# A change to a kernel

A Trainium2 kernel in raw Bass. Each change is traced through the code before it is run; then its result is given, and at the end why.

## The inputs

From the reference program:

~~~python
kernel_name = 'mk_dlrm_tower_d1_rec_r8_a581c6'
~~~

The reference program's inputs, by name, type and shape:

~~~text
r_dense_features: float32 [2048, 128]
ids: int32 [2048, 26]
tbl_0: float32 [1250, 128]
tbl_1: float32 [125000, 128]
tbl_2: float32 [12500, 128]
tbl_3: float32 [1250, 128]
tbl_4: float32 [1000, 128]
tbl_5: float32 [1250, 128]
tbl_6: float32 [1250, 128]
tbl_7: float32 [12500, 128]
tbl_8: float32 [1250, 128]
tbl_9: float32 [1000, 128]
tbl_10: float32 [1250, 128]
tbl_11: float32 [1000, 128]
tbl_12: float32 [1000, 128]
tbl_13: float32 [12500, 128]
tbl_14: float32 [1000, 128]
tbl_15: float32 [1250, 128]
tbl_16: float32 [1250, 128]
tbl_17: float32 [12500, 128]
tbl_18: float32 [12500, 128]
tbl_19: float32 [1250, 128]
tbl_20: float32 [1000, 128]
tbl_21: float32 [1000, 128]
tbl_22: float32 [1250, 128]
tbl_23: float32 [12500, 128]
tbl_24: float32 [12500, 128]
tbl_25: float32 [1000, 128]
W_top1: float32 [607, 512]
b_top1: float32 [512]
W_top2: float32 [512, 256]
b_top2: float32 [256]
W_top3: float32 [256, 1]
~~~

## The kernel

This version passes the check below. Parts that the changes do not touch are left out, as marked.

~~~python
from contextlib import ExitStack
import concourse.bass as bass
from concourse import mybir
BATCH, DIM = 2048, 128
ROWS = (1250, 125000, 12500, 1250, 1000, 1250, 1250, 12500, 1250, 1000, 1250, 1000, 1000, 12500, 1000, 1250,
        1250, 12500, 12500, 1250, 1000, 1000, 1250, 12500, 12500, 1000)
FIELDS = len(ROWS)
SHORT, LONG = 1000, 1250
LONGS = [f for f in range(FIELDS) if ROWS[f] == LONG][:1]
ONE_HOT = [f for f in range(FIELDS) if ROWS[f] == SHORT] + LONGS
GATHERED = [f for f in range(FIELDS) if f not in ONE_HOT]
PART_ROWS = 125
EVEN_ROWS = PART_ROWS // 16 * 16
VECTORS = FIELDS + 1
DENSE = VECTORS - 1
PAIRS = VECTORS * (VECTORS - 1) // 2
DELTAS = VECTORS // 2
TILE = 128
TILES = 2
CHUNK = TILES * TILE
CHUNKS = BATCH // CHUNK
ALL_TILES = CHUNKS * TILES
LAST = CHUNKS - 1
BANK = 512
QUADS = 4
STRIP = 32
PRODUCT_ROWS = STRIP * (QUADS - 1) + VECTORS
CHUNK_GROUPS = CHUNK // QUADS
STEP_GROUPS = 16
TILE_STEPS = TILE // QUADS // STEP_GROUPS
CHUNK_STEPS = TILES * TILE_STEPS
VISITS = 2
VISIT_GROUPS = STEP_GROUPS // VISITS
BATCH_SIZES = (4, 4, 4, 4, 1)
TILE_ROWS = len(GATHERED)
TILE_BATCHES = len(BATCH_SIZES)
assert sum(BATCH_SIZES) == TILE_ROWS
CHUNK_BATCHES = TILES * TILE_BATCHES
RING = TILES * TILE_ROWS
TILE_SLOTS = 3
PAIR = BANK // CHUNK
HOT = len(ONE_HOT)
HOT_PAIRS = -(-HOT // PAIR)
WIDTHS = [min(PAIR, HOT - PAIR * j) for j in range(HOT_PAIRS)]
PARTS = [ROWS[ONE_HOT[PAIR * j]] // PART_ROWS for j in range(HOT_PAIRS)]
FIRST_PART = [sum(WIDTHS[n] * PARTS[n] for n in range(j)) for j in range(HOT_PAIRS + 1)]
FIRST_MASK = [sum(PARTS[:j]) for j in range(HOT_PAIRS + 1)]
MASKS = FIRST_MASK[-1]
COPIED_PARTS = 2 * BANK // DIM
MASK_RING = 8
ID_RING = 5
BANKS = 4
assert CHUNK_STEPS == BANKS
KINDS = [ROWS[SHORT_] // PART_ROWS for SHORT_ in (ONE_HOT[0], ONE_HOT[-1])]
HIDDEN1, HIDDEN2 = 512, 256
PAIR_TILES = 3
PAIR_ROWS = PAIRS // PAIR_TILES
KTILES = PAIR_TILES + 1
MTILES1, MTILES2 = HIDDEN1 // 128, HIDDEN2 // 128
HALVES = 2
HALF = CHUNK // HALVES
HALF_GROUPS = CHUNK_GROUPS // HALVES
Y_ROWS = STRIP + 1
WRAP = VECTORS + DELTAS - 1
SLOT = QUADS * CHUNK_GROUPS
SLOTS = VECTORS * WRAP + (VECTORS + 1) * (VECTORS - 1) + 1
FIRST_SLOT = VECTORS * (WRAP - DELTAS)
QUAD_DMAS = 3
SCRATCH_DMAS = QUAD_DMAS * QUADS
def tile_batch(b):
    first = sum(BATCH_SIZES[:b])
    return range(first, first + BATCH_SIZES[b])
def batch_of_row(g):
    tile, v = divmod(g, TILE_ROWS)
    return tile * TILE_BATCHES + max(b for b in range(TILE_BATCHES) if tile_batch(b)[0] <= v)
def part_of(h, k):
    j, m = divmod(h, PAIR)
    return FIRST_PART[j] + m * PARTS[j] + k
def build(nc, dense, ids, ids_of_field, tables, w1, b1, w2, b2, w3, out):
    fp32, fp32r, int32 = mybir.dt.float32, mybir.dt.float32r, mybir.dt.int32
    ALU, ACT = mybir.AluOpType, mybir.ActivationFunctionType
    scratch = [nc.dram_tensor(f"scratch{n}", (SLOTS, QUADS, CHUNK_GROUPS), fp32, kind="Internal").ap()
               for n in range(2)]
    with ExitStack() as ctx:
        def sb(name, shape, dt=fp32):
            return ctx.enter_context(nc.sbuf_tensor(name, shape, dt))
        def ps(name, shape):
            return ctx.enter_context(nc.psum_tensor(name, shape, fp32))
        def sem(name):
            return ctx.enter_context(nc.semaphore(name))
        identity = sb("identity", [128, 128])
        row_of_int = sb("row_of_int", [128, sum(KINDS)], int32)
        ids_sb = sb("ids_sb", [TILE, ALL_TILES, FIELDS], int32)
        hot_ids = sb("hot_ids", [128, ID_RING, PAIR * CHUNK], int32)
        masks = sb("masks", [PART_ROWS, MASK_RING, PAIR * CHUNK], fp32r)
        high = sb("high", [PART_ROWS, FIRST_PART[-1], DIM], fp32r)
        low = sb("low", [PART_ROWS, FIRST_PART[-1], DIM], fp32r)
        rows = sb("rows", [TILE, RING, DIM])
        vectors = sb("vectors", [DIM, TILE_SLOTS * TILE, VECTORS])
        products = sb("products", [128, VECTORS, CHUNK_GROUPS])
        dense_sb = sb("dense_sb", [DIM, 2, CHUNK])
        features = sb("features", [128, KTILES, CHUNK])
        w1_sb = sb("w1_sb", [128, KTILES, HIDDEN1])
# ... lines 104 to 111 left out
                 (products[:, :, :].rearrange("p x g -> p (x g)"), (2,)),
                 (w2_sb[:, :, :].rearrange("p k n -> p (k n)"), (3,)),
                 (w1_sb[:, :, :].rearrange("p k n -> p (k n)"), (4, 5)),
                 (features[:, :, :].rearrange("p k n -> p (k n)"), (6,)),
                 (hidden1[:, :, :].rearrange("p k n -> p (k n)"), (7,)))
        def stage(h):
            for place, hs in spare:
                if h in hs:
                    at = sum(PARTS[before // PAIR] for before in hs[:hs.index(h)]) * DIM
                    return place[:, at:at + PARTS[h // PAIR] * DIM].rearrange("p (k d) -> p k d", d=DIM)
        moved = ps("moved", [128, BANK])
        banks = ps("banks", [128, BANKS, BANK])
        mlp = ps("mlp", [128, 2, BANK])
        copied = mlp[:, :, :].rearrange("p a b -> p (a b)").rearrange("p (k d) -> p k d", d=DIM)
        row_of = ps("row_of", [128, BANK])
        ids_loaded = [sem(f"ids_loaded{n}") for n in range(2)]
        hot_ids_loaded = [sem(f"hot_ids_loaded{n}") for n in range(ID_RING)]
        dense_loaded = [sem(f"dense_loaded{n}") for n in range(2)]
        table_loaded = [sem(f"table_loaded{n}") for n in range(HOT)]
        weights_loaded = sem("weights_loaded")
        constants_made = sem("constants_made")
        rows_loaded = [sem(f"rows_loaded{b}") for b in range(CHUNK_BATCHES)]
        rows_numbered = sem("rows_numbered")
        high_made = sem("high_made")
        table_copied = sem("table_copied")
        low_made = sem("low_made")
# ... lines 138 to 144 left out
        batch_kept = sem("batch_kept")
        step_ready = sem("step_ready")
        step_kept = sem("step_kept")
# ... lines 148 to 154 left out
        second_kept = sem("second_kept")
# ... lines 156 to 158 left out
        WEIGHTS = 7
        CONSTANTS = 4
        def of_tile(t):
            return t % TILE_SLOTS * TILE
        def of_chunk(c, v, count):
            first, second = of_tile(TILES * c), of_tile(TILES * c + 1)
            whole = vectors[:, first:first + 1, v:v + 1]
            return bass.AP(whole.tensor, whole.offset,
                           [list(whole.ap[0]), [1, count], [(second - first) * VECTORS, TILES], [VECTORS, TILE]])
        def write_quad(engine, c, q, written, half=None):
            groups = slice(0, CHUNK_GROUPS) if half is None else groups_of(half)
            at = q * CHUNK_GROUPS if half is None else half * HALF + q * HALF_GROUPS
# ... lines 171 to 181 left out
        def groups_of(half):
            return slice(half * HALF_GROUPS, (half + 1) * HALF_GROUPS)
        def samples_of(half):
            return slice(half * HALF, (half + 1) * HALF)
        block = ctx.enter_context(nc.Block())
        @block.sync
        def _(sp):
            def load_ids(n, tiles):
                sp.dma_start(ids_sb[:, tiles, :],
                             ids[tiles.start * TILE:tiles.stop * TILE, :].rearrange("(t p) f -> p t f", p=TILE))\
                    .then_inc(ids_loaded[n], 16)
            def load_table(h):
                table, parts = tables[ONE_HOT[h]], PARTS[h // PAIR]
                for p in (slice(0, EVEN_ROWS), slice(EVEN_ROWS, PART_ROWS)):
                    sp.dma_start(stage(h)[p, :, :],
                                 table[p.start * parts:p.stop * parts, :].rearrange("(p k) d -> p k d", k=parts))\
                        .then_inc(table_loaded[h], 16)
            def load_hot_ids(c, j):
                n = c * HOT_PAIRS + j
                if c >= CHUNKS:
                    return
                if n >= ID_RING:
                    c_, j_ = divmod(n - ID_RING, HOT_PAIRS)
                    sp.wait_ge(mask_made, c_ * MASKS + FIRST_MASK[j_ + 1])
                first, size = j * PAIR * CHUNK, WIDTHS[j] * CHUNK
                sp.dma_start(hot_ids[:, n % ID_RING, 0:size],
                             ids_of_field[c:c + 1, first:first + size].broadcast_to([128, size])).then_inc(hot_ids_loaded[n % ID_RING], 16)
            def load_dense(c):
                if c >= CHUNKS:
                    return
                if c >= 2:
                    sp.wait_ge(dense_kept, c - 1)
                sp.dma_start(dense_sb[:, c % 2, :], dense[c * DIM:(c + 1) * DIM, :]).then_inc(dense_loaded[c % 2], 16)
            def write_products(c):
                sp.wait_ge(step_kept, (c + 1) * CHUNK_STEPS)
                if c >= 2:
                    sp.wait_ge(pairs_loaded, 16 * (c - 1))
                for q in range(QUADS):
                    write_quad(sp, c, q, scratch_written)
            def load_pairs(c):
                sp.wait_ge(scratch_written, 16 * SCRATCH_DMAS * (c + 1))
                if c:
                    sp.wait_ge(first_ready, MTILES1 * c)
                sp.dma_start(features[0:PAIR_ROWS, 0:PAIR_TILES, :],
                             scratch[c % 2][FIRST_SLOT:FIRST_SLOT + PAIRS, :, :]
                             .rearrange("(k p) q g -> p k (q g)", p=PAIR_ROWS)).then_inc(pairs_loaded, 16)
            def store_y(c):
                if c < 0:
                    return
                sp.wait_ge(y_kept, c + 1)
                for half in range(HALVES):
                    first = c * CHUNK + half * HALF
                    sp.dma_start(out[first:first + HALF, :].rearrange("b o -> o b"),
                                 hidden2[half * STRIP:half * STRIP + 1, 1, 0:HALF]).then_inc(out_written, 16)
            def write_last(half):
                sp.wait_ge(step_kept, LAST * CHUNK_STEPS + (half + 1) * TILE_STEPS)
                if half == 0:
                    sp.wait_ge(pairs_loaded, 16 * (LAST - 1))
                for q in range(QUADS if half == 0 else QUADS // 2):
                    write_quad(sp, LAST, q, scratch_written, half)
            def load_last(half):
                if half:
                    sp.wait_ge(scratch_written, 16 * (SCRATCH_DMAS * (LAST + 2) - QUADS // 2 * QUAD_DMAS))
                    sp.wait_ge(last_written, 16 * QUADS // 2 * QUAD_DMAS)
                else:
                    sp.wait_ge(scratch_written, 16 * SCRATCH_DMAS * (LAST + 1))
                    sp.wait_ge(first_ready, MTILES1 * LAST)
                sp.dma_start(features[0:PAIR_ROWS, 0:PAIR_TILES, samples_of(half)],
                             scratch[LAST % 2][FIRST_SLOT:FIRST_SLOT + PAIRS, :, :]
                             .rearrange("(k p) q g -> p k (q g)", p=PAIR_ROWS)[:, :, samples_of(half)])\
                    .then_inc(half_loaded[half], 16)
            def store_last(half):
                first = LAST * CHUNK + half * HALF
                sp.wait_ge(y_kept, LAST + half + 1)
                sp.dma_start(out[first:first + HALF, :].rearrange("b o -> o b"),
                             hidden2[0:1, 1, samples_of(half)]).then_inc(out_written, 16)
# ... lines 258 to 268 left out
            load_hot_ids(0, 3)
            load_table(7)
            load_table(8)
            load_hot_ids(0, 4)
            load_dense(0)
            load_ids(1, slice(TILES, ALL_TILES))
            for j in range(HOT_PAIRS):
                load_hot_ids(1, j)
            load_dense(1)
            sp.wait_ge(low_made, HOT)
            sp.wait_ge(mask_used, MASKS + 1)
            for into, source in (
                (w1_sb[0:PAIR_ROWS, 0:PAIR_TILES, :], w1[0:PAIRS, :].rearrange("(k p) n -> p k n", p=PAIR_ROWS)),
# ... lines 282 to 289 left out
            def chunk(i):
                write_products(i - 1)
                load_pairs(i - 1)
                load_hot_ids(i + 1, 0)
                load_hot_ids(i + 1, 1)
                load_dense(i + 1)
                store_y(i - 2)
                load_hot_ids(i + 1, 2)
                load_hot_ids(i + 1, 3)
                load_hot_ids(i + 1, 4)
# ... lines 300 to 307 left out
            store_last(1)
            sp.wait_ge(out_written, 16 * HALVES * CHUNKS)
        @block.gpsimd
        def _(pool):
            nc.gpsimd.memset(identity[:, :], 0.0).then_inc(constants_made, 1)
            for n, parts in enumerate(KINDS):
                first = sum(KINDS[:n])
                nc.gpsimd.iota(row_of_int[:, first:first + parts], pattern=[[1, parts]], base=0,
                               channel_multiplier=parts)\
                    .then_inc(constants_made, 1)
            pool.wait_ge(constants_made, CONSTANTS - 1)
            nc.gpsimd.affine_select(out=identity[:, :], in_=identity[:, :], compare_op=ALU.not_equal, fill=1.0,
                                    base=0, pattern=[[-1, 128]], channel_multiplier=1).then_inc(constants_made, 1)
            def gather(tile, b):
                last = tile * TILE_ROWS + tile_batch(b)[-1]
                if last >= RING:
                    pool.wait_ge(batch_ready, batch_of_row(last - RING) + 1)
                for v in tile_batch(b):
                    f = GATHERED[v]
                    pool.indirect_dma_start(
                        rows[:, (tile * TILE_ROWS + v) % RING, :], None, tables[f][:, :],
                        bass.IndirectOffsetOnAxis(ap=ids_sb[:, tile, f:f + 1], axis=0),
                    ).then_inc(rows_loaded[tile % TILES * TILE_BATCHES + b], 16)
            for tile in range(ALL_TILES):
                if tile == 0:
                    pool.wait_ge(ids_loaded[0], 16)
                if tile == TILES:
                    pool.wait_ge(ids_loaded[1], 16)
                for b in range(TILE_BATCHES):
                    gather(tile, b)
        @block.tensor
        def _(pe):
            def turn(t, b):
                if t >= ALL_TILES:
                    return
                n = t * TILE_BATCHES + b
                batch = tile_batch(b)
                pe.wait_ge(rows_loaded[t % TILES * TILE_BATCHES + b], (t // TILES + 1) * 16 * len(batch))
                if n:
                    pe.wait_ge(batch_kept, n)
                for m, v in enumerate(batch):
                    last = nc.tensor.transpose(moved[:, m * TILE:(m + 1) * TILE],
                                               rows[:, (t * TILE_ROWS + v) % RING, :], identity[:, :])
                last.then_inc(batch_ready, 1)
            def look_up(c, j, ks=None):
                ks = ks or range(PARTS[j])
                if c == 0:
                    pe.wait_ge(low_made, PAIR * j + WIDTHS[j])
                elif j < BANKS and ks[0] == 0:
                    pe.wait_ge(step_kept, (c - 1) * CHUNK_STEPS + j + 1)
                if j >= BANKS and ks[0] == 0:
                    pe.wait_ge(pair_kept, c * HOT_PAIRS + j - BANKS + 1)
                for k in ks:
                    mask = c * MASKS + FIRST_MASK[j] + k
                    pe.wait_ge(mask_made, mask + 1)
                    for m in range(WIDTHS[j]):
                        for part in (high, low):
                            last = nc.tensor.matmul(banks[:, j % BANKS, m * CHUNK:(m + 1) * CHUNK], part[:, part_of(j * PAIR + m, k), :],
                                                    masks[:, mask % MASK_RING, m * CHUNK:(m + 1) * CHUNK],
                                                    start=(part is high and m == 0 and k == 0),
                                                    stop=(part is low and m == WIDTHS[j] - 1 and k == PARTS[j] - 1))
                    last.then_inc(mask_used, 1)
            def multiply(c, s, visits=range(VISITS)):
                for visit in visits:
                    multiply_part(c, s, visit)
            def multiply_part(c, s, visit):
                if s == 0 and visit == 0:
                    pe.wait_ge(batch_kept, c * CHUNK_BATCHES + TILE_BATCHES)
                    pe.wait_ge(pair_kept, (c + 1) * HOT_PAIRS)
                    pe.wait_ge(dense_placed, c + 1)
                if s == TILE_STEPS and visit == 0:
                    pe.wait_ge(batch_kept, (c + 1) * CHUNK_BATCHES)
                t, of_step = divmod(s, TILE_STEPS)
                for g in range(visit * VISIT_GROUPS, (visit + 1) * VISIT_GROUPS):
                    at = of_tile(c * TILES + t) + (of_step * STEP_GROUPS + g) * QUADS
                    for q in range(QUADS):
                        one = vectors[:, at + q, :]
                        to = q * STRIP
                        last = nc.tensor.matmul(banks[to:to + VECTORS, s, g * VECTORS:(g + 1) * VECTORS],
                                                one, one, start=True, stop=True, tile_position=(0, to))
                if visit == VISITS - 1:
                    last.then_inc(step_ready, 1)
            def first_layer(c, m):
                if c < 0:
                    return
                if m == 0:
# ... lines 394 to 397 left out
                    else:
                        pe.wait_ge(second_kept, MTILES2 * c)
                        pe.wait_ge(y_kept, c)
                if m >= 2:
                    pe.wait_ge(first_kept, MTILES1 * c + m - 1)
                for k in range(KTILES):
                    height = PAIR_ROWS if k < PAIR_TILES else DIM
                    last = nc.tensor.matmul(mlp[:, m % 2, 0:CHUNK], w1_sb[0:height, k, m * 128:(m + 1) * 128],
                                            features[0:height, k, :], start=(k == 0), stop=(k == KTILES - 1))
                last.then_inc(first_ready, 1)
            def second_layer(c, m, ks=range(MTILES1)):
                if c < 0:
                    return
                if m == 0:
                    pe.wait_ge(first_kept, MTILES1 * (c + 1))
                for k in ks:
                    last = nc.tensor.matmul(mlp[:, m, 0:CHUNK], w2_sb[:, k, m * 128:(m + 1) * 128], hidden1[:, k, :],
                                            start=(k == 0), stop=(k == MTILES1 - 1))
                if MTILES1 - 1 in ks:
                    last.then_inc(second_ready, 1)
            def last_layer(c):
                if c < 0:
                    return
                for m in range(MTILES2):
                    pe.wait_ge(second_kept, MTILES2 * c + m + 1)
                    for half in range(HALVES):
                        to = half * STRIP
                        last = nc.tensor.matmul(mlp[to:to + 1, 0, 0:HALF], w3_sb[:, m:m + 1],
                                                hidden2[:, m, :].rearrange("d (q g) -> d q g", q=QUADS)[:, :, groups_of(half)],
                                                start=(m == 0), stop=(m == MTILES2 - 1),
                                                tile_position=(0, to))
                last.then_inc(y_ready, 1)
            def first_of_half(half, m, ks):
                place = banks[:, m % 2, 0:HALF] if half == 0 else \
                    (mlp[:, 0, 0:HALF], mlp[:, 1, 0:HALF], row_of[:, 0:HALF], banks[:, 0, 0:HALF])[m]
                if half == 0 and m == 0:
                    pe.wait_ge(half_loaded[0], 16)
                    pe.wait_ge(dense_kept, CHUNKS)
                    pe.wait_ge(step_kept, LAST * CHUNK_STEPS + TILE_STEPS)
                if half == 0 and m >= 2:
                    pe.wait_ge(first_kept, MTILES1 * LAST + m - 1)
                if half and m == 0:
                    pe.wait_ge(y_kept, LAST)
                if half and m == 2:
                    pe.wait_ge(mask_made, CHUNKS * MASKS)
                if half and PAIR_TILES not in ks:
                    pe.wait_ge(half_loaded[1], 16)
# ... lines 445 to 449 left out
                if PAIR_TILES - 1 in ks:
                    last.then_inc(first_ready, 1)
            def second_of_half(half):
                firsts = MTILES1 * (LAST + half)
                pe.wait_ge(step_kept, CHUNKS * CHUNK_STEPS)
                if half:
                    pe.wait_ge(second_kept, MTILES2 * CHUNKS)
                for k in range(MTILES1):
                    pe.wait_ge(first_kept, firsts + k + 1)
# ... lines 459 to 464 left out
            def last_of_half(half):
                if half:
                    pe.wait_ge(y_kept, CHUNKS)
                pe.wait_ge(second_kept, MTILES2 * (CHUNKS + half))
                for m in range(MTILES2):
                    last = nc.tensor.matmul(moved[0:1, 0:HALF], w3_sb[:, m:m + 1],
                                            hidden2[:, m, samples_of(half)],
                                            start=(m == 0), stop=(m == MTILES2 - 1))
                last.then_inc(y_ready, 1)
# ... lines 474 to 518 left out
            def second_chunk():
                turn(2, 0)
                look_up(1, 1)
                turn(2, 1)
                look_up(1, 2)
                turn(2, 2)
                look_up(1, 3)
                turn(2, 3)
                look_up(1, 4)
                turn(2, 4)
                end_of_chunk(1)
# ... lines 530 to 574 left out
        def _(dve):
            def split(h):
                dve.wait_ge(high_made, h + 1)
                dve.wait_ge(table_copied, h + 1)
                for first, last, whole in ((0, COPIED_PARTS, copied), (COPIED_PARTS, PARTS[h // PAIR], stage(h))):
                    if first < last:
                        p = slice(part_of(h, first), part_of(h, last))
                        done = nc.vector.tensor_tensor(low[:, p, :], whole[0:PART_ROWS, first:last, :],
                                                       high[:, p, :].bitcast(fp32), ALU.subtract)
                done.then_inc(low_made, 1)
            def make_masks(c, j, ks=None):
                n = c * HOT_PAIRS + j
                dve.wait_ge(hot_ids_loaded[n % ID_RING], 16 * (n // ID_RING + 1))
                for k in ks or range(PARTS[j]):
                    mask = c * MASKS + FIRST_MASK[j] + k
                    if mask >= MASK_RING:
                        dve.wait_ge(mask_used, mask + 1 - MASK_RING)
                    row = sum(KINDS[:KINDS.index(PARTS[j])]) + k
                    size = WIDTHS[j] * CHUNK
                    nc.vector.tensor_tensor(masks[:, mask % MASK_RING, 0:size],
                                            hot_ids[0:PART_ROWS, n % ID_RING, 0:size],
                                            row_of[0:PART_ROWS, row:row + 1].broadcast_to([PART_ROWS, size]),
                                            ALU.is_equal).then_inc(mask_made, 1)
            def place_dense(c):
                if c >= 1:
                    dve.wait_ge(step_ready, (TILES * c - 1) * TILE_STEPS)
                dve.wait_ge(dense_loaded[c % 2], 16 * (c // 2 + 1))
                nc.vector.tensor_copy(of_chunk(c, DENSE, 1),
                                      dense_sb[:, c % 2, :].rearrange("d (v t s) -> d v t s", v=1, t=TILES))\
                    .then_inc(dense_placed, 1)
            def keep_step(c, s):
                first = s * STEP_GROUPS
                dve.wait_ge(step_ready, c * CHUNK_STEPS + s + 1)
                nc.vector.tensor_copy(
                    products[0:PRODUCT_ROWS, ::-1, first:first + STEP_GROUPS].rearrange("p x g -> p g x"),
                    banks[0:PRODUCT_ROWS, s, 0:STEP_GROUPS * VECTORS]
                    .rearrange("p (g x) -> p g x", g=STEP_GROUPS)).then_inc(step_kept, 1)
            def keep_second():
                dve.wait_ge(second_ready, MTILES2 * LAST)
                dve.wait_ge(out_written, 16 * HALVES * (LAST - 1))
                nc.vector.tensor_scalar(hidden2[:, 1, :], mlp[:, 1, 0:CHUNK], b2_sb[:, 1:2], 0.0,
                                        ALU.add, ALU.max).then_inc(second_kept, 1)
            def keep_y():
                dve.wait_ge(y_ready, LAST)
                nc.vector.tensor_copy(
                    hidden2[0:Y_ROWS, 1, 0:HALF].rearrange("o (g q) -> o q g", q=QUADS),
                    mlp[0:Y_ROWS, 0, 0:HALF].rearrange("o (q g) -> o q g", q=QUADS)).then_inc(y_kept, 1)
            def first_of_half(m):
                dve.wait_ge(first_ready, MTILES1 * LAST + m + 1)
                nc.vector.tensor_scalar(hidden1[:, m, samples_of(0)], banks[:, m % 2, 0:HALF], b1_sb[:, m:m + 1], 0.0,
                                        ALU.add, ALU.max).then_inc(first_kept, 1)
            def end():
                keep_second()
# ... lines 628 to 633 left out
                for m in range(MTILES2):
                    if m == MTILES2 - 1:
                        dve.wait_ge(out_written, 16 * HALVES * LAST)
                    dve.wait_ge(second_ready, MTILES2 * LAST + m + 1)
                    nc.vector.tensor_scalar(hidden2[:, m, samples_of(0)], banks[:, MTILES2 + m, 0:HALF],
                                            b2_sb[:, m:m + 1], 0.0, ALU.add, ALU.max).then_inc(second_kept, 1)
                dve.wait_ge(y_ready, CHUNKS)
                nc.vector.tensor_copy(
                    hidden2[0:1, 1, samples_of(0)].rearrange("o (g q) -> o q g", q=QUADS),
                    moved[0:1, 0:HALF].rearrange("o (q g) -> o q g", q=QUADS)).then_inc(y_kept, 1)
                m = MTILES2 - 1
                dve.wait_ge(second_ready, MTILES2 * CHUNKS + m + 1)
                nc.vector.tensor_scalar(hidden2[:, m, samples_of(1)], banks[:, MTILES2 + m, 0:HALF], b2_sb[:, m:m + 1],
                                        0.0, ALU.add, ALU.max).then_inc(second_kept, 1)
            def keep_dense(c):
                if c:
                    dve.wait_ge(first_ready, MTILES1 * c)
                else:
                    dve.wait_ge(low_made, HOT)
                dve.wait_ge(dense_loaded[c % 2], 16 * (c // 2 + 1))
                halves = 1 if c < LAST else HALVES
                nc.vector.tensor_copy(features[:, PAIR_TILES, :].rearrange("d (h q g) -> d h q g", h=halves, q=QUADS),
                                      dense_sb[:, c % 2, :].rearrange("d (h g q) -> d h q g", h=halves, q=QUADS))\
                    .then_inc(dense_kept, 1)
            dve.wait_ge(constants_made, CONSTANTS)
            nc.vector.tensor_copy(row_of[:, 0:sum(KINDS)], row_of_int[:, :]).then_inc(rows_numbered, 1)
            dve.wait_ge(rows_numbered, 1)
            make_masks(0, 0)
            split(0)
            split(1)
            split(2)
            for j in range(1, HOT_PAIRS - 1):
                make_masks(0, j, range(0, 4))
                split(PAIR * j + 1)
                make_masks(0, j, range(4, PARTS[j]))
                split(PAIR * j + 2)
            make_masks(0, HOT_PAIRS - 1)
            place_dense(0)
            def sum_weights():
                dve.wait_ge(weights_loaded, 16 * WEIGHTS)
                nc.vector.tensor_tensor(w1_sb[:, PAIR_TILES, :], w1_sb[:, PAIR_TILES, :], w1_again[:, :],
                                        ALU.add).then_inc(weights_summed, 1)
            for i in range(1, CHUNKS):
                make_masks(i, 0)
# ... lines 678 to 687 left out
        def _(act):
            def round_table(h):
                act.wait_ge(table_loaded[h], 32)
                p = slice(part_of(h, 0), part_of(h, PARTS[h // PAIR]))
                nc.scalar.activation(high[:, p, :], stage(h)[0:PART_ROWS, :, :], ACT.Copy).then_inc(high_made, 1)
            def copy_table(h):
                act.wait_ge(table_loaded[h], 32)
                if h:
                    act.wait_ge(low_made, h)
                nc.scalar.activation(copied[0:PART_ROWS, :, :], stage(h)[0:PART_ROWS, 0:COPIED_PARTS, :], ACT.Copy)\
                    .then_inc(table_copied, 1)
            def keep_pair(c, j):
                if j == 0 and c >= 1:
                    act.wait_ge(step_ready, (TILES * c - 1) * TILE_STEPS)
                act.wait_ge(mask_used, c * MASKS + FIRST_MASK[j + 1])
                nc.scalar.activation(of_chunk(c, TILE_ROWS + j * PAIR, WIDTHS[j]),
                                     banks[:, j % BANKS, 0:WIDTHS[j] * CHUNK]
                                     .rearrange("d (v t s) -> d v t s", v=WIDTHS[j], t=TILES), ACT.Copy)\
                    .then_inc(pair_kept, 1)
            def keep_batch(t, b):
                if t >= ALL_TILES:
                    return
                n = t * TILE_BATCHES + b
                batch = tile_batch(b)
                at = of_tile(t)
                if b == 0 and t == TILE_SLOTS - 1:
                    act.wait_ge(low_made, HOT)
                if b == 0 and t >= TILE_SLOTS:
                    act.wait_ge(step_ready, (t - TILE_SLOTS + 1) * TILE_STEPS)
                act.wait_ge(batch_ready, n + 1)
                nc.scalar.activation(
                    vectors[:, at:at + TILE, batch[0]:batch[-1] + 1].rearrange("d s v -> d v s"),
                    moved[:, 0:len(batch) * TILE].rearrange("d (v s) -> d v s", s=TILE), ACT.Copy)\
                    .then_inc(batch_kept, 1)
            def keep_step(c, s):
                n = c * CHUNK_STEPS + s
                first = s * STEP_GROUPS
                if n == 0:
                    act.wait_ge(low_made, HOT)
                if s == 0 and c:
                    act.wait_ge(scratch_written, 16 * SCRATCH_DMAS * c)
                act.wait_ge(step_ready, n + 1)
                nc.scalar.activation(
                    products[0:PRODUCT_ROWS, ::-1, first:first + STEP_GROUPS].rearrange("p x g -> p g x"),
                    banks[0:PRODUCT_ROWS, s, 0:STEP_GROUPS * VECTORS]
                    .rearrange("p (g x) -> p g x", g=STEP_GROUPS),
                    ACT.Copy).then_inc(step_kept, 1)
            def keep_first(c, m):
                if c < 0:
                    return
                if m == 0 and c:
                    act.wait_ge(second_ready, MTILES2 * c)
                if m == 0 and c == 0:
                    act.wait_ge(weights_loaded, 16 * WEIGHTS)
                act.wait_ge(first_ready, MTILES1 * c + m + 1)
                nc.scalar.activation(hidden1[:, m, :], mlp[:, m % 2, 0:CHUNK], ACT.Relu, bias=b1_sb[:, m:m + 1])\
                    .then_inc(first_kept, 1)
            def keep_second(c, m):
                if c < 0:
                    return
                if m == 0:
                    if c == 0:
                        act.wait_ge(weights_summed, 1)
                    else:
                        act.wait_ge(out_written, 16 * HALVES * c)
                act.wait_ge(second_ready, MTILES2 * c + m + 1)
                nc.scalar.activation(hidden2[:, m, :], mlp[:, m, 0:CHUNK], ACT.Relu, bias=b2_sb[:, m:m + 1])\
                    .then_inc(second_kept, 1)
            def keep_y(c):
                if c < 0:
                    return
                act.wait_ge(y_ready, c + 1)
                nc.scalar.activation(
                    hidden2[0:Y_ROWS, 1, 0:HALF].rearrange("o (g q) -> o q g", q=QUADS),
                    mlp[0:Y_ROWS, 0, 0:HALF].rearrange("o (q g) -> o q g", q=QUADS), ACT.Copy).then_inc(y_kept, 1)
            def keep_last():
                firsts = MTILES1 * CHUNKS
                samples = samples_of(1)
                places = (mlp[:, 0, 0:HALF], mlp[:, 1, 0:HALF], row_of[:, 0:HALF], banks[:, 0, 0:HALF])
                for m in range(MTILES1):
                    act.wait_ge(first_ready, firsts + m + 1)
                    nc.scalar.activation(hidden1[:, m, samples], places[m], ACT.Relu,
                                         bias=b1_sb[:, m:m + 1]).then_inc(first_kept, 1)
                act.wait_ge(second_ready, MTILES2 * CHUNKS + 1)
                nc.scalar.activation(hidden2[:, 0, samples], banks[:, MTILES2, 0:HALF], ACT.Relu,
                                     bias=b2_sb[:, 0:1]).then_inc(second_kept, 1)
                act.wait_ge(y_ready, CHUNKS + 1)
                nc.scalar.activation(
                    hidden2[0:1, 1, samples].rearrange("o (g q) -> o q g", q=QUADS),
                    moved[0:1, 0:HALF].rearrange("o (q g) -> o q g", q=QUADS), ACT.Copy).then_inc(y_kept, 1)
            def first_chunk():
                copy_table(0)
# ... lines 780 to 802 left out
                keep_batch(0, 3)
                keep_pair(0, 3)
                keep_batch(0, 4)
                keep_batch(1, 0)
                keep_pair(0, 4)
                keep_batch(1, 1)
                keep_step(0, 0)
                keep_batch(1, 2)
                keep_step(0, 1)
                keep_batch(1, 3)
                keep_batch(1, 4)
                keep_step(0, 2)
                keep_pair(1, 0)
                keep_step(0, 3)
            def second_chunk():
                keep_batch(2, 0)
                keep_pair(1, 1)
                keep_batch(2, 1)
                keep_pair(1, 2)
                keep_batch(2, 2)
                keep_pair(1, 3)
                keep_batch(2, 3)
                keep_pair(1, 4)
                keep_batch(2, 4)
                end_of_chunk(1)
# ... lines 828 to 864 left out
            keep_step(LAST, 2)
            act.wait_ge(step_kept, CHUNKS * CHUNK_STEPS)
            for q in range(QUADS // 2, QUADS):
                write_quad(act, LAST, q, last_written, 1)
            keep_last()
def _w1_order():
    at = {}
    for a in range(VECTORS):
        for b in range(a + 1, VECTORS):
            at[a, b] = DIM + len(at)
    reference = [f + 1 for f in GATHERED + ONE_HOT] + [0]
    order = []
    for delta in range(DELTAS, 0, -1):
        for i in range(VECTORS):
            a, b = reference[i], reference[(i + delta) % VECTORS]
            order.append(at[min(a, b), max(a, b)])
    return order + list(range(DIM)) + list(range(DIM + PAIRS, DIM + PAIRS + DIM))
def kernel(**inputs):
# ... lines 883 to 888 left out
    def declare(name, a):
        arrays[f"in_{name}_dram"] = _np.ascontiguousarray(a)
        return nc.dram_tensor(f"in_{name}_dram", a.shape, _mybir.dt.from_np(a.dtype), kind="ExternalInput").ap()
    def chunk_by_chunk(a):
        return a.reshape(CHUNKS, CHUNK, -1).transpose(0, 2, 1)
    dense = declare("dense", chunk_by_chunk(_np.asarray(inputs["r_dense_features"])).reshape(CHUNKS * DIM, CHUNK))
    ids = declare("ids", inputs["ids"])
    ids_of_field = declare("ids_of_field",
                           chunk_by_chunk(_np.asarray(inputs["ids"])[:, ONE_HOT]).reshape(CHUNKS, -1))
    tables = [declare(f"tbl_{f}", inputs[f"tbl_{f}"]) for f in range(FIELDS)]
    w1 = declare("w1", _np.asarray(inputs["W_top1"])[_w1_order()])
    def columns(name):
        return declare(name, _np.asarray(inputs[name]).reshape(-1, 128).T)
    rest = [columns("b_top1"), declare("W_top2", inputs["W_top2"]), columns("b_top2"), columns("W_top3")]
    out = nc.dram_tensor("out_0_dram", (BATCH, 1), _mybir.dt.float32, kind="ExternalOutput").ap()
# ... lines 904 to 907 left out
~~~

## The check

Each version is built for the chip and then run in the instruction-level simulator with its race detector on. The run must end, and the outputs must be finite and agree with the reference within bounds. A version can fail by a data race, a semaphore race, a deadlock, NaN or inf, wrong values, a read of memory that it has not written, or a refusal by the build. The simulator fills memory that was never written with NaN and refuses most reads of bytes that still belong to an earlier tile.

## Change 1, to the kernel above

~~~diff
--- before.py
+++ after.py
@@ -6,9 +6,11 @@
         1250, 12500, 12500, 1250, 1000, 1000, 1250, 12500, 12500, 1000)
 FIELDS = len(ROWS)
 SHORT, LONG = 1000, 1250
-LONGS = [f for f in range(FIELDS) if ROWS[f] == LONG][:1]
-ONE_HOT = [f for f in range(FIELDS) if ROWS[f] == SHORT] + LONGS
-GATHERED = [f for f in range(FIELDS) if f not in ONE_HOT]
+SHORTS = [f for f in range(FIELDS) if ROWS[f] == SHORT]
+ALWAYS, SOMETIMES = [f for f in range(FIELDS) if ROWS[f] == LONG][:2]
+LOOKED_UP = (5, 7)
+ONE_HOT = SHORTS + [ALWAYS]
+GATHERED = [f for f in range(FIELDS) if f not in ONE_HOT and f != SOMETIMES] + [SOMETIMES]
 PART_ROWS = 125
 EVEN_ROWS = PART_ROWS // 16 * 16
 VECTORS = FIELDS + 1
@@ -34,7 +36,7 @@
 BATCH_SIZES = (4, 4, 4, 4, 1)
 TILE_ROWS = len(GATHERED)
 TILE_BATCHES = len(BATCH_SIZES)
-assert sum(BATCH_SIZES) == TILE_ROWS
+assert sum(BATCH_SIZES) == TILE_ROWS and BATCH_SIZES[-1] == 1
 CHUNK_BATCHES = TILES * TILE_BATCHES
 RING = TILES * TILE_ROWS
 TILE_SLOTS = 3
@@ -46,6 +48,7 @@
 FIRST_PART = [sum(WIDTHS[n] * PARTS[n] for n in range(j)) for j in range(HOT_PAIRS + 1)]
 FIRST_MASK = [sum(PARTS[:j]) for j in range(HOT_PAIRS + 1)]
 MASKS = FIRST_MASK[-1]
+ALL_PARTS = FIRST_PART[-1] + PARTS[-1]
 COPIED_PARTS = 2 * BANK // DIM
 MASK_RING = 8
 ID_RING = 5
@@ -67,12 +70,23 @@
 FIRST_SLOT = VECTORS * (WRAP - DELTAS)
 QUAD_DMAS = 3
 SCRATCH_DMAS = QUAD_DMAS * QUADS
+def batches_of(t):
+    return TILE_BATCHES - (t // TILES in LOOKED_UP)
+def batches_before(t):
+    return sum(batches_of(n) for n in range(t))
+def rows_before(t):
+    return sum(TILE_ROWS - (n // TILES in LOOKED_UP) for n in range(t))
+def fields_of(c, j):
+    if j < HOT_PAIRS - 1:
+        return (PAIR * j, PAIR * j + 1)
+    return (HOT, HOT - 1) if c in LOOKED_UP else (HOT - 1,)
 def tile_batch(b):
     first = sum(BATCH_SIZES[:b])
     return range(first, first + BATCH_SIZES[b])
 def batch_of_row(g):
-    tile, v = divmod(g, TILE_ROWS)
-    return tile * TILE_BATCHES + max(b for b in range(TILE_BATCHES) if tile_batch(b)[0] <= v)
+    tile = max(t for t in range(ALL_TILES) if rows_before(t) <= g)
+    v = g - rows_before(tile)
+    return batches_before(tile) + max(b for b in range(TILE_BATCHES) if tile_batch(b)[0] <= v)
 def part_of(h, k):
     j, m = divmod(h, PAIR)
     return FIRST_PART[j] + m * PARTS[j] + k
@@ -93,8 +107,9 @@
         ids_sb = sb("ids_sb", [TILE, ALL_TILES, FIELDS], int32)
         hot_ids = sb("hot_ids", [128, ID_RING, PAIR * CHUNK], int32)
         masks = sb("masks", [PART_ROWS, MASK_RING, PAIR * CHUNK], fp32r)
-        high = sb("high", [PART_ROWS, FIRST_PART[-1], DIM], fp32r)
-        low = sb("low", [PART_ROWS, FIRST_PART[-1], DIM], fp32r)
+        high = sb("high", [PART_ROWS, ALL_PARTS, DIM], fp32r)
+        low = sb("low", [PART_ROWS, ALL_PARTS, DIM], fp32r)
+        last_table = sb("last_table", [PART_ROWS, PARTS[-1], DIM])
         rows = sb("rows", [TILE, RING, DIM])
         vectors = sb("vectors", [DIM, TILE_SLOTS * TILE, VECTORS])
         products = sb("products", [128, VECTORS, CHUNK_GROUPS])
@@ -115,6 +130,8 @@
                  (features[:, :, :].rearrange("p k n -> p (k n)"), (6,)),
                  (hidden1[:, :, :].rearrange("p k n -> p (k n)"), (7,)))
         def stage(h):
+            if h == HOT:
+                return last_table[:, :, :]
             for place, hs in spare:
                 if h in hs:
                     at = sum(PARTS[before // PAIR] for before in hs[:hs.index(h)]) * DIM
@@ -127,7 +144,7 @@
         ids_loaded = [sem(f"ids_loaded{n}") for n in range(2)]
         hot_ids_loaded = [sem(f"hot_ids_loaded{n}") for n in range(ID_RING)]
         dense_loaded = [sem(f"dense_loaded{n}") for n in range(2)]
-        table_loaded = [sem(f"table_loaded{n}") for n in range(HOT)]
+        table_loaded = [sem(f"table_loaded{n}") for n in range(HOT + 1)]
         weights_loaded = sem("weights_loaded")
         constants_made = sem("constants_made")
         rows_loaded = [sem(f"rows_loaded{b}") for b in range(CHUNK_BATCHES)]
@@ -191,7 +208,7 @@
                              ids[tiles.start * TILE:tiles.stop * TILE, :].rearrange("(t p) f -> p t f", p=TILE))\
                     .then_inc(ids_loaded[n], 16)
             def load_table(h):
-                table, parts = tables[ONE_HOT[h]], PARTS[h // PAIR]
+                table, parts = tables[(ONE_HOT + [SOMETIMES])[h]], PARTS[h // PAIR]
                 for p in (slice(0, EVEN_ROWS), slice(EVEN_ROWS, PART_ROWS)):
                     sp.dma_start(stage(h)[p, :, :],
                                  table[p.start * parts:p.stop * parts, :].rearrange("(p k) d -> p k d", k=parts))\
@@ -203,7 +220,8 @@
                 if n >= ID_RING:
                     c_, j_ = divmod(n - ID_RING, HOT_PAIRS)
                     sp.wait_ge(mask_made, c_ * MASKS + FIRST_MASK[j_ + 1])
-                first, size = j * PAIR * CHUNK, WIDTHS[j] * CHUNK
+                size = len(fields_of(c, j)) * CHUNK
+                first = (j + 1) * PAIR * CHUNK - size
                 sp.dma_start(hot_ids[:, n % ID_RING, 0:size],
                              ids_of_field[c:c + 1, first:first + size].broadcast_to([128, size])).then_inc(hot_ids_loaded[n % ID_RING], 16)
             def load_dense(c):
@@ -272,6 +290,7 @@
             load_hot_ids(0, 4)
             load_dense(0)
             load_ids(1, slice(TILES, ALL_TILES))
+            load_table(HOT)
             for j in range(HOT_PAIRS):
                 load_hot_ids(1, j)
             load_dense(1)
@@ -319,13 +338,13 @@
             nc.gpsimd.affine_select(out=identity[:, :], in_=identity[:, :], compare_op=ALU.not_equal, fill=1.0,
                                     base=0, pattern=[[-1, 128]], channel_multiplier=1).then_inc(constants_made, 1)
             def gather(tile, b):
-                last = tile * TILE_ROWS + tile_batch(b)[-1]
+                last = rows_before(tile) + tile_batch(b)[-1]
                 if last >= RING:
                     pool.wait_ge(batch_ready, batch_of_row(last - RING) + 1)
                 for v in tile_batch(b):
                     f = GATHERED[v]
                     pool.indirect_dma_start(
-                        rows[:, (tile * TILE_ROWS + v) % RING, :], None, tables[f][:, :],
+                        rows[:, (rows_before(tile) + v) % RING, :], None, tables[f][:, :],
                         bass.IndirectOffsetOnAxis(ap=ids_sb[:, tile, f:f + 1], axis=0),
                     ).then_inc(rows_loaded[tile % TILES * TILE_BATCHES + b], 16)
             for tile in range(ALL_TILES):
@@ -333,24 +352,29 @@
                     pool.wait_ge(ids_loaded[0], 16)
                 if tile == TILES:
                     pool.wait_ge(ids_loaded[1], 16)
-                for b in range(TILE_BATCHES):
+                for b in range(batches_of(tile)):
                     gather(tile, b)
         @block.tensor
         def _(pe):
             def turn(t, b):
                 if t >= ALL_TILES:
                     return
-                n = t * TILE_BATCHES + b
+                if b >= batches_of(t):
+                    return
+                n = batches_before(t) + b
                 batch = tile_batch(b)
-                pe.wait_ge(rows_loaded[t % TILES * TILE_BATCHES + b], (t // TILES + 1) * 16 * len(batch))
+                loads = sum(b < batches_of(n) for n in range(t % TILES, t + 1, TILES))
+                pe.wait_ge(rows_loaded[t % TILES * TILE_BATCHES + b], loads * 16 * len(batch))
                 if n:
                     pe.wait_ge(batch_kept, n)
                 for m, v in enumerate(batch):
                     last = nc.tensor.transpose(moved[:, m * TILE:(m + 1) * TILE],
-                                               rows[:, (t * TILE_ROWS + v) % RING, :], identity[:, :])
+                                               rows[:, (rows_before(t) + v) % RING, :], identity[:, :])
                 last.then_inc(batch_ready, 1)
             def look_up(c, j, ks=None):
                 ks = ks or range(PARTS[j])
+                if c == min(LOOKED_UP) and j == HOT_PAIRS - 1:
+                    pe.wait_ge(low_made, HOT + 1)
                 if c == 0:
                     pe.wait_ge(low_made, PAIR * j + WIDTHS[j])
                 elif j < BANKS and ks[0] == 0:
@@ -360,23 +384,24 @@
                 for k in ks:
                     mask = c * MASKS + FIRST_MASK[j] + k
                     pe.wait_ge(mask_made, mask + 1)
-                    for m in range(WIDTHS[j]):
+                    fields = fields_of(c, j)
+                    for m, h in enumerate(fields):
                         for part in (high, low):
-                            last = nc.tensor.matmul(banks[:, j % BANKS, m * CHUNK:(m + 1) * CHUNK], part[:, part_of(j * PAIR + m, k), :],
+                            last = nc.tensor.matmul(banks[:, j % BANKS, m * CHUNK:(m + 1) * CHUNK], part[:, part_of(h, k), :],
                                                     masks[:, mask % MASK_RING, m * CHUNK:(m + 1) * CHUNK],
                                                     start=(part is high and m == 0 and k == 0),
-                                                    stop=(part is low and m == WIDTHS[j] - 1 and k == PARTS[j] - 1))
+                                                    stop=(part is low and h == fields[-1] and k == PARTS[j] - 1))
                     last.then_inc(mask_used, 1)
             def multiply(c, s, visits=range(VISITS)):
                 for visit in visits:
                     multiply_part(c, s, visit)
             def multiply_part(c, s, visit):
                 if s == 0 and visit == 0:
-                    pe.wait_ge(batch_kept, c * CHUNK_BATCHES + TILE_BATCHES)
+                    pe.wait_ge(batch_kept, batches_before(TILES * c + 1))
                     pe.wait_ge(pair_kept, (c + 1) * HOT_PAIRS)
                     pe.wait_ge(dense_placed, c + 1)
                 if s == TILE_STEPS and visit == 0:
-                    pe.wait_ge(batch_kept, (c + 1) * CHUNK_BATCHES)
+                    pe.wait_ge(batch_kept, batches_before(TILES * (c + 1)))
                 t, of_step = divmod(s, TILE_STEPS)
                 for g in range(visit * VISIT_GROUPS, (visit + 1) * VISIT_GROUPS):
                     at = of_tile(c * TILES + t) + (of_step * STEP_GROUPS + g) * QUADS
@@ -590,7 +615,7 @@
                     if mask >= MASK_RING:
                         dve.wait_ge(mask_used, mask + 1 - MASK_RING)
                     row = sum(KINDS[:KINDS.index(PARTS[j])]) + k
-                    size = WIDTHS[j] * CHUNK
+                    size = len(fields_of(c, j)) * CHUNK
                     nc.vector.tensor_tensor(masks[:, mask % MASK_RING, 0:size],
                                             hot_ids[0:PART_ROWS, n % ID_RING, 0:size],
                                             row_of[0:PART_ROWS, row:row + 1].broadcast_to([PART_ROWS, size]),
@@ -604,12 +629,14 @@
                     .then_inc(dense_placed, 1)
             def keep_step(c, s):
                 first = s * STEP_GROUPS
+                dve.wait_ge(step_kept, c * CHUNK_STEPS + s)
                 dve.wait_ge(step_ready, c * CHUNK_STEPS + s + 1)
                 nc.vector.tensor_copy(
                     products[0:PRODUCT_ROWS, ::-1, first:first + STEP_GROUPS].rearrange("p x g -> p g x"),
                     banks[0:PRODUCT_ROWS, s, 0:STEP_GROUPS * VECTORS]
                     .rearrange("p (g x) -> p g x", g=STEP_GROUPS)).then_inc(step_kept, 1)
             def keep_second():
+                dve.wait_ge(second_kept, MTILES2 * LAST - 1)
                 dve.wait_ge(second_ready, MTILES2 * LAST)
                 dve.wait_ge(out_written, 16 * HALVES * (LAST - 1))
                 nc.vector.tensor_scalar(hidden2[:, 1, :], mlp[:, 1, 0:CHUNK], b2_sb[:, 1:2], 0.0,
@@ -668,6 +695,7 @@
                 make_masks(0, j, range(4, PARTS[j]))
                 split(PAIR * j + 2)
             make_masks(0, HOT_PAIRS - 1)
+            split(HOT)
             place_dense(0)
             def sum_weights():
                 dve.wait_ge(weights_loaded, 16 * WEIGHTS)
@@ -700,14 +728,18 @@
                 if j == 0 and c >= 1:
                     act.wait_ge(step_ready, (TILES * c - 1) * TILE_STEPS)
                 act.wait_ge(mask_used, c * MASKS + FIRST_MASK[j + 1])
-                nc.scalar.activation(of_chunk(c, TILE_ROWS + j * PAIR, WIDTHS[j]),
-                                     banks[:, j % BANKS, 0:WIDTHS[j] * CHUNK]
-                                     .rearrange("d (v t s) -> d v t s", v=WIDTHS[j], t=TILES), ACT.Copy)\
+                width = len(fields_of(c, j))
+                first = TILE_ROWS + 1 + j * PAIR if j < HOT_PAIRS - 1 else TILE_ROWS + 1 - width
+                nc.scalar.activation(of_chunk(c, first, width),
+                                     banks[:, j % BANKS, 0:width * CHUNK]
+                                     .rearrange("d (v t s) -> d v t s", v=width, t=TILES), ACT.Copy)\
                     .then_inc(pair_kept, 1)
             def keep_batch(t, b):
                 if t >= ALL_TILES:
                     return
-                n = t * TILE_BATCHES + b
+                if b >= batches_of(t):
+                    return
+                n = batches_before(t) + b
                 batch = tile_batch(b)
                 at = of_tile(t)
                 if b == 0 and t == TILE_SLOTS - 1:
@@ -806,6 +838,8 @@
                 keep_batch(1, 0)
                 keep_pair(0, 4)
                 keep_batch(1, 1)
+                round_table(HOT)
+                copy_table(HOT)
                 keep_step(0, 0)
                 keep_batch(1, 2)
                 keep_step(0, 1)
@@ -872,7 +906,7 @@
     for a in range(VECTORS):
         for b in range(a + 1, VECTORS):
             at[a, b] = DIM + len(at)
-    reference = [f + 1 for f in GATHERED + ONE_HOT] + [0]
+    reference = [f + 1 for f in GATHERED + [ALWAYS] + SHORTS] + [0]
     order = []
     for delta in range(DELTAS, 0, -1):
         for i in range(VECTORS):
@@ -894,7 +928,7 @@
     dense = declare("dense", chunk_by_chunk(_np.asarray(inputs["r_dense_features"])).reshape(CHUNKS * DIM, CHUNK))
     ids = declare("ids", inputs["ids"])
     ids_of_field = declare("ids_of_field",
-                           chunk_by_chunk(_np.asarray(inputs["ids"])[:, ONE_HOT]).reshape(CHUNKS, -1))
+                           chunk_by_chunk(_np.asarray(inputs["ids"])[:, SHORTS + [SOMETIMES, ALWAYS]]).reshape(CHUNKS, -1))
     tables = [declare(f"tbl_{f}", inputs[f"tbl_{f}"]) for f in range(FIELDS)]
     w1 = declare("w1", _np.asarray(inputs["W_top1"])[_w1_order()])
     def columns(name):
~~~

### Trace

1. Hunks in order.
- Field lists: SHORTS, ALWAYS, SOMETIMES, LOOKED_UP = (5, 7); GATHERED gets SOMETIMES last.
- Assert that the last batch has one row; ALL_PARTS.
- Helpers `batches_of`, `batches_before`, `rows_before`, `fields_of`; new `batch_of_row`.
- `high` and `low` grow, `last_table` is new; `stage(HOT)`; one more `table_loaded`.
- `load_table`, `load_hot_ids` (size and offset), `load_table(HOT)` on SP.
- `gather`, `turn`, `look_up`, `multiply_part`: batch, ring and field indices.
- DVE: mask width, added waits in `keep_step` and `keep_second`, `split(HOT)`.
- ACT: `keep_pair` columns, `keep_batch` skip, `round_table(HOT)` and `copy_table(HOT)`.
- Host: `reference` order and `ids_of_field` columns.

2. Constants. SHORTS = 4, 9, 11, 12, 14, 20, 21, 25 (8 fields); ALWAYS = 0, SOMETIMES = 3. HOT = 9, HOT_PAIRS = 5, WIDTHS = 2,2,2,2,1, PARTS = 8,8,8,8,10, FIRST_PART = 0,16,32,48,64,74, MASKS = 42, ALL_PARTS = 84. GATHERED has 26 - 9 = 17 rows = 4+4+4+4+1, so batch 4 is exactly SOMETIMES. `part_of(9, k)` gives j = 4, m = 1, 64 + 10 + k = 74..83, inside 84 and disjoint from field 8 at 64..73.

3. Do columns agree with W_top1's order? Pairs j = 0..3 land at 18, 20, 22, 24, so SHORTS fill 18..25. Pair 4 lands at 17 with width 1, or 16..17 with width 2. `reference` is GATHERED (SOMETIMES at 16), ALWAYS at 17, SHORTS, dense at 26. `fields_of(5, 4)` = (9, 8), so m = 0 is SOMETIMES into 16 and m = 1 is ALWAYS into 17. They agree.

4. Ids of pair 4. `ids_of_field` is now ten columns of 256 per chunk, SHORTS then SOMETIMES, ALWAYS. For j = 4, `(j + 1) * PAIR * CHUNK - size` is 2560 - 256 = 2304 (ALWAYS) or 2560 - 512 = 2048 (both, same order as the matmul's m). For j < 4 it is j * 512 as before. DMA, masks and `keep_pair` all take the same width, and 512 fits both rings. Nothing unwritten is read.

5. PSUM of the wider pair. Chunk 5, j = 4 writes `banks[:, 0, 0:512]`, one 2 KiB bank. Only the high, m = 0, k = 0 matmul starts; its clear covers the bank, so m = 1 overwrites first and then adds, which is the Trainium skill's PSUM rule for two groups in one bank with a single `first_mm`. Before it, `pair_kept >= c*5 + 1` shows that pair 0 has left bank 0. After it, `keep_pair` waits `mask_used` for 42 masks of the chunk, and `multiply_part` waits `pair_kept (c+1)*5`. Closed.

6. Ring of gathered rows. RING = 34. Tiles 10, 11, 14, 15 carry 16 rows: rows_before(10) = 170, (11) = 186, (12) = 202, (13) = 219, (14) = 236, (15) = 252.
Tile 0: no wait. Tile 11, b = 0: last 189, 189 - 34 = 155 = tile 9, v = 2, batch 0. Tile 12, b = 0: 205 - 34 = 171, tile 10, v = 1, batch 0. Tile 12, b = 4: 218 - 34 = 184, tile 10, v = 14, batch 3; batches_before(10) = 50, wait 54. Tile 15, b = 3: 267 - 34 = 233, tile 13, v = 14, batch 3. The earlier slots of each batch belong to the same or earlier batches, covered by the monotone `batch_ready`.

7. Can two tiles be in flight on one `rows_loaded`? The Trainium skill warns that two DMAs in flight on a shared semaphore can satisfy a wait early. For four-row batches the shift is at most 2 rows, from v = 3, 7, 11, 15 to no less than 1, 5, 9, 13, still the same batch of tile t - 2. So its turn has passed the wait. The single-row batch does slip to batch 3 at tiles 12 and 13 only, where the previous users are tiles 8 and 9, long turned. The count for tile 12, b = 4 is tiles 0,2,4,6,8,12 = 6, times 16; six gathers were issued. No semaphore race.

8. Batch counts. `turn` and `keep_batch` skip the same (t, 4) and number by `batches_before`. `multiply_part` waits `batches_before(2c+1)`: c = 0 gives 5; c = 5 gives 54, c = 7 gives 72, and total is 76. For the skipped column 16, the reader waits `pair_kept`. The slot overwrite by `keep_pair` is guarded at j = 0 by `step_ready >= (2c-1)*2`, and ACT runs pair 4 later.

9. The tenth table. SP loads 112 + 13 partitions of `last_table`, raising `table_loaded[9]` to 32. ACT's `round_table(9)` waits 32; `copy_table(9)` waits `low_made >= 9`, so split(8) has left `copied`. `split(9)` waits 10 and 10, takes parts 0..7 from `copied` and 8..9 from `last_table`. `look_up(5, 4)` waits `low_made >= 10`. Existing `low_made >= HOT` waits guard old staging areas, none of which is `last_table`.

10. Does PE overwrite `mlp` while split(9) reads it? `place_dense(0)` stands after `split(HOT)` on DVE, a strict FIFO, and `multiply_part(0, 0)` waits `dense_placed 1`; the first layer needs pairs formed from those products. Ordered.

11. Deadlock around split(9)? DVE holds `place_dense(0)` until ACT does table 9, which follows `keep_batch(1, 1)`, so PE must issue turn(1, 1) before multiply(0, 0). PE's first chunk lies in left-out lines. ACT's printed order has keep_pair(0, 4), keep_batch(1, 1), then keep_step(0, 0), which fits that PE order but does not prove it. ACT's `keep_pair(0, 4)` needs all 42 masks, which DVE makes before split(9); no cycle there.

12. Added DVE waits. `keep_step(7, 3)` waits `step_kept 31`; ACT prints `keep_step(LAST, 2)` before its wait for 32. `keep_second` waits 13, met by second-layer half m = 0 of chunk 6. They order mixed increments and add no visible cycle; parts of `end` are left out.

13. Space. Growth is 2 * 5120 + 5120 = 15360 bytes. Printed tensors: 512 + 72 + 1664 + 10240 + 16384 + 37888 + 37888 + 17408 + 41472 + 6912 + 2048 + 4096 + 8192 = 184776. Used but undeclared in print: w1_again (a view of hidden2), w2_sb, hidden1, hidden2 and small columns, about 10272 if shaped as used. Sum about 210408 against about 208 KiB. Tight, yet it fits; the left-out declarations prevent an exact total.

14. Weighing. No certain fault was found. The riskiest access is the tenth table's reuse of `copied`, closed by `act.wait_ge(low_made, h)` and by `dense_placed` behind `split(HOT)`. Residual doubts are the space margin and the unseen PE order in the first chunk. The forecast is that the version passes.

Verdict before the run: it passes the check (chance of passing: 83 in 100).

### Result

The version passed the check.

## Why change 1 passed

A near version failed with a semaphore race:

~~~text
SemaphoreRace: PE (I-5590) waits for semaphore $153 second_kept >= 13, which can be met by Activation (I-6960) (incremented it to 13) and also by DVE (I-6458) (incremented it to 14): on hardware the wait may pass after either.
~~~

From that version to this one:

~~~diff
--- before.py
+++ after.py
@@ -637,4 +637,5 @@
                     .rearrange("p (g x) -> p g x", g=STEP_GROUPS)).then_inc(step_kept, 1)
             def keep_second():
+                dve.wait_ge(second_kept, MTILES2 * LAST - 1)
                 dve.wait_ge(second_ready, MTILES2 * LAST)
                 dve.wait_ge(out_written, 16 * HALVES * (LAST - 1))
~~~

The place that could most easily break is the count of `second_kept` for chunk 6. ACT raises it to 13 with `m = 0`, and DVE's `keep_second` raises it for `m = 1`. PE's `last_layer` waits `MTILES2 * c + m + 1` = 2*6 + 0 + 1 = 13 before it reads `hidden2[:, 0, :]`, which ACT writes.

In the near version DVE waits only for `second_ready` 14 and `out_written` 192. Neither wait proves ACT's increment here, directly or through another engine, so DVE could make the count 13 first. The message says so: PE's wait (I-5590) can be met by ACT (I-6960) or by DVE (I-6458). The one line that differs, `dve.wait_ge(second_kept, MTILES2 * LAST - 1)`, waits for 13. DVE's own increment comes after that wait, so only ACT can supply the 13.

The rule comes from the message: a wait must not be one that can be met by either of two engines' increments that nothing orders. The starting kernel passed without this line; whether anything ordered the two increments there is not visible in the printed lines. An early PE read of `hidden2` on a chip is possible for the near version, but was not run.

The wider pair also holds: one `start` for bank 0, and ids, masks and `keep_pair` all sized by `fields_of`.

The trace in hindsight. Step 12 met the deciding line: `keep_second` waits 13, and the added waits "order mixed increments". It gave this half a sentence and did not set out PE's wait for 13 in `last_layer` or what an early DVE increment would do. Step 14 instead ranked the reuse of `copied` as riskiest.

Step 11 rested on PE's left-out order in the first chunk, step 12 on left-out calls in `end`, and step 13 on undeclared tensors. The sum recounts to 184776 + 15360 + 10272 = 210408, which is about 2,400 bytes under about 212,800. The pass settles that the build finds room and that no cycle stops the simulated run.

To carry over. When two engines increment one semaphore in turn, check every wait for the earlier count: the later engine's increment must be ordered after the earlier engine's increment or after that wait, not only after the data both of them consume.
